# A change to a kernel

A Trainium2 kernel in Tile for eight cores. Each change is traced through the code before it is run; then its result is given, and at the end why.

## The inputs

From the reference program:

~~~python
kernel_name = 'mk_recurrent_d1_jaxref_r4_5c8bf4'
~~~

The reference program's inputs, by name, type and shape, before any split over the cores:

~~~text
L0_attn_x: bfloat16 [8, 512, 256]
L0_attn_W1q: bfloat16 [256, 256]
L0_attn_b1q: bfloat16 [256]
L0_attn_W2q: bfloat16 [256, 256]
L0_attn_b2q: bfloat16 [256]
L0_attn_W1k: bfloat16 [256, 256]
L0_attn_b1k: bfloat16 [256]
L0_attn_W2k: bfloat16 [256, 256]
L0_attn_b2k: bfloat16 [256]
L0_attn_W1v: bfloat16 [256, 256]
L0_attn_b1v: bfloat16 [256]
L0_attn_W2v: bfloat16 [256, 256]
L0_attn_b2v: bfloat16 [256]
L0_attn_ln_w: bfloat16 [256]
L0_attn_ln_b: bfloat16 [256]
L0_ffn_W1: bfloat16 [1024, 256]
L0_ffn_b1: bfloat16 [1024]
L0_ffn_W2: bfloat16 [256, 1024]
L0_ffn_b2: bfloat16 [256]
~~~

## The kernel

This version passes the check below.

~~~python
import concourse.bass as bass
from concourse import mybir
from concourse.libnrt import (
    PhysicalAddress,
    get_dma_mask_from_physical,
    logical_to_physical_core_id,
)
BF = mybir.dt.bfloat16
F32 = mybir.dt.float32
ACTF = mybir.ActivationFunctionType
ALU = mybir.AluOpType
AX = mybir.AxisListType
ENG = mybir.EngineType
P = 128
ALL = [list(range(8))]
SCALE = float(1.0 / (256.0 * 512.0) ** 0.5)
CHIP = ("core_a", "core_b", "hbm")
DIE = ("core_b", "hbm")
PIECES = [(0, 0, 128), (1, 0, 128), (2, 0, 64), (2, 64, 128), (3, 0, 64), (3, 64, 128)]
def input_shard_spec():
    return {
        "L0_attn_x": (CHIP, None, None),
        "L0_ffn_W1": (DIE, None),
        "L0_ffn_W2": (None, DIE),
        "L0_ffn_b1": (DIE,),
    }
def kernel(tc, ins, outs):
    nc = tc.nc
    out = outs[0]
    x = ins["L0_attn_x"]
    with (
        tc.sbuf_pool(name="const", bufs=1) as const,
        tc.sbuf_pool(name="work", bufs=2) as work,
        tc.psum_pool(name="ps", bufs=6) as psum,
        tc.psum_pool(name="pst", bufs=2) as psumt,
    ):
        def tile(shape, dt, name):
            return const.tile(shape, dt, name=name)
        xs = tile([P, 4, 256], BF, "xs")
        wsh = tile([P, 2, 2, 256], BF, "wsh")
        W1 = {n: tile([P, 2, 256], BF, f"w1{n}") for n in "qkv"}
        W2 = {n: tile([P, 2, 256], BF, f"w2{n}") for n in "qkv"}
        browA = tile([8, P], BF, "browA")
        browB = tile([4, P], BF, "browB")
        b2v = tile([P, 256], BF, "b2v")
        b2z = tile([P, 256], BF, "b2z")
        lnw = tile([P, 256], BF, "lnw")
        lnb = tile([P, 256], BF, "lnb")
        every = tile([5, 2], F32, "every")
        own1 = tile([P, 2, 258], BF, "own1")
        own2 = tile([P, 2, 256], BF, "own2")
        all1 = tile([P, 3, 2, 258], BF, "all1")
        all2 = tile([P, 3, 2, 256], BF, "all2")
        recv = [tile([P, 8, 256], BF, f"recv{t}") for t in range(4)]
        def row(key, r):
            return ins[key].rearrange("(k p) -> k p", p=P) if r else ins[key].rearrange("(o c) -> o c", o=1)
        def wld(key):
            return ins[key].rearrange("(k p) c -> p k c", p=P)
        nc.vector.memset(every[:], 1e-5 * 262144.0)
        with (
            tc.collective(replica_groups=ALL, shared_outs=[every[:], all1[:], all2[:]] + [r[:] for r in recv], sems=3 + len(PIECES)) as cc,
            tc.manual_schedule(engines={ENG.PE, ENG.DVE, ENG.Activation, ENG.SP, ENG.Pool}),
        ):
            def spread(parts, one):
                for arm in tc.SwitchCoreId([ENG.Pool], n=256):
                    base = arm.logical - arm.logical % 8
                    rank = arm.logical % 8
                    par = arm.node_id_4 & 1
                    mates = [rank - rank % 4 + (rank + d) % 4 for d in (1, 2, 3)]
                    phys = {r: logical_to_physical_core_id(base + r, par, trn_type="TRN2") for r in mates + [rank]}
                    pa = {r: PhysicalAddress.from_phys(phys[r], node_id=arm.node_id_4) for r in mates}
                    emask = 0xFFFF
                    for r in mates:
                        emask &= get_dma_mask_from_physical(phys[rank], phys[r])
                    for at, sem in parts:
                        if one:
                            dsts = [bass.Dst(at((rank - r) % 4), rid=pa[r].rid, pnc=pa[r].pnc, write_sem=sem.sem) for r in mates]
                            cc.remote_dma_fused([bass.RemoteDMATransfer(dma_engine_mask=emask & -emask, src=bass.Src(at(0)), dsts=dsts)])
                        else:
                            for r in mates:
                                cc.remote_dma(at((rank - r) % 4), at(0), remote_sem=sem, pid=pa[r].pnc, routing_id=pa[r].rid, dma_engine_mask=emask)
            nc.gpsimd.memset(b2z[:], 0.0)
            xr = x[0].rearrange("(t p) c -> p t c", p=P)
            nc.sync.dma_start(out=xs[:, 0:2, :], in_=xr[:, 0:2, :])
            nc.scalar.dma_start(out=xs[:, 2:4, :], in_=xr[:, 2:4, :])
            nc.sync.dma_start(out=wsh[:, 0], in_=wld("L0_ffn_W1"))
            nc.scalar.dma_start(out=wsh[:, 1], in_=wld("L0_ffn_W2"))
            nc.scalar.preload_act_table(ACTF.Gelu)
            nc.sync.dma_start(out=W1["q"][:], in_=wld("L0_attn_W1q"))
            for i, n in enumerate("qkv"):
                nc.sync.dma_start(out=browA[2 * i : 2 * i + 2, :], in_=row(f"L0_attn_b1{n}", 1))
            nc.sync.dma_start(out=W1["k"][:], in_=wld("L0_attn_W1k"))
            nc.sync.dma_start(out=browA[6:8, :], in_=row("L0_ffn_b1", 1))
            nc.sync.dma_start(out=W1["v"][:], in_=wld("L0_attn_W1v"))
            nc.sync.dma_start(out=W2["q"][:], in_=wld("L0_attn_W2q"))
            nc.sync.dma_start(out=browB[0:2, :], in_=row("L0_attn_b2q", 1))
            nc.sync.dma_start(out=W2["k"][:], in_=wld("L0_attn_W2k"))
            nc.sync.dma_start(out=browB[2:4, :], in_=row("L0_attn_b2k", 1))
            nc.sync.dma_start(out=W2["v"][:], in_=wld("L0_attn_W2v"))
            nc.sync.dma_start(out=b2v[:], in_=row("L0_attn_b2v", 0).broadcast_to([P, 256]))
            nc.sync.dma_start(out=lnw[:], in_=row("L0_attn_ln_w", 0).broadcast_to([P, 256]))
            nc.sync.dma_start(out=lnb[:], in_=row("L0_attn_ln_b", 0).broadcast_to([P, 256]))
            nc.sync.dma_start(out=b2z[0:1, :], in_=row("L0_ffn_b2", 0))
            warm = tile([P, 512], BF, "warm")
            nc.vector.memset(warm[:], 0.0)
            mhalf = tile([P, 4], F32, "mhalf")
            nc.vector.memset(mhalf[:], -0.5)
            ones = tile([P, P], F32, "ones")
            nc.vector.memset(ones[:], 1.0 / 262144.0)
            row0 = tile([P, P], BF, "row0")
            nc.gpsimd.memset(row0[:], 0.0)
            nc.gpsimd.memset(row0[0:1, :], 1.0)
            onec = tile([P, 1], F32, "onec")
            nc.vector.memset(onec[:], 1.0)
            ident = tile([P, P], BF, "ident")
            nc.gpsimd.memset(ident[:], 1.0)
            nc.gpsimd.affine_select(out=ident[:], in_=ident[:], compare_op=ALU.is_equal, fill=0.0, base=0, pattern=[[-1, P]], channel_multiplier=1)
            mask = tile([P, P], F32, "mask")
            nc.gpsimd.memset(mask[:], SCALE)
            nc.gpsimd.affine_select(out=mask[:], in_=mask[:], compare_op=ALU.is_ge, fill=0.0, base=0, pattern=[[1, P]], channel_multiplier=-1)
            def spin(n):
                for _ in range(n):
                    pw = psum.tile([P, 512], F32, name="pw", tag="ps")
                    nc.tensor.matmul(pw[:], warm[:, 0:P], warm[:], start=True, stop=True)
            st = tile([P, 4, 6], F32, "st")
            mv = tile([P, 4, 2], F32, "mv")
            ve = tile([P, 4], F32, "ve")
            rstd = tile([P, 4], F32, "rstd")
            xn = tile([P, 4, 256], BF, "xn")
            xnT = tile([P, 2, 512], BF, "xnT")
            def ln_aggr(g):
                sl = slice(2 * g, 2 * g + 2)
                for t in (2 * g, 2 * g + 1):
                    nc.vector.bn_aggr(out=mv[:, t, :], in_=st[:, t, :])
                nc.vector.tensor_scalar(out=ve[:, sl], in0=mv[:, sl, 1], scalar1=1e-5, scalar2=None, op0=ALU.add)
                nc.gpsimd.tensor_tensor(out=rstd[:, sl], in0=ve[:, sl], in1=mhalf[:, sl], op=ALU.pow)
            xnp = {}
            def ln_norm(g):
                for t in (2 * g, 2 * g + 1):
                    nc.vector.tensor_scalar(out=xn[:, t, :], in0=xs[:, t, :], scalar1=mv[:, t, 0:1], scalar2=rstd[:, t : t + 1], op0=ALU.subtract, op1=ALU.mult)
                pt = psumt.tile([P, 2, 2, P], BF, name="ptx", tag="pt")
                for t in range(2):
                    for k in range(2):
                        nc.tensor.transpose(pt[:, k, t, :], xn[:, 2 * g + t, k * P : (k + 1) * P], ident[:])
                xnp[g] = pt
            def ln_evac(g):
                nc.vector.tensor_copy(xnT[:, :, g * 256 : (g + 1) * 256], xnp[g][:].rearrange("p k t c -> p k (t c)"))
            spin(9)
            for t in (0, 1):
                nc.vector.bn_stats(out=st[:, t, :], in_=xs[:, t, :])
            ln_aggr(0)
            for t in (2, 3):
                nc.vector.bn_stats(out=st[:, t, :], in_=xs[:, t, :])
            asum = tile([P, 2], F32, "asum")
            junk = tile([P, 512], BF, "junk")
            for i in range(2):
                nc.scalar.activation(out=junk[:], in_=wsh[:, i].rearrange("p a b -> p (a b)"), func=ACTF.Abs, accum_out=asum[:, i : i + 1])
            pg = psumt.tile([1, 2], F32, name="pg", tag="pt")
            nc.tensor.matmul(pg[:], onec[:], asum[:], start=True, stop=True)
            ln_norm(0)
            ln_aggr(1)
            nc.vector.tensor_copy(every[0:1, :], pg[:])
            spread([(lambda sl: every[sl : sl + 1, :], cc.sems[0])], True)
            ln_evac(0)
            ptw = psumt.tile([P, 2, 512], BF, name="ptw", tag="pt")
            for b in range(2):
                for k in range(2):
                    nc.tensor.transpose(ptw[:, b, k * P : (k + 1) * P], wsh[:, 0, b, k * P : (k + 1) * P], ident[:])
                for k in range(2):
                    nc.tensor.transpose(ptw[:, b, 256 + k * P : 256 + (k + 1) * P], wsh[:, 1, k, b * P : (b + 1) * P], ident[:])
            wT = tile([P, 2, 512], BF, "wT")
            nc.scalar.copy(wT[:], ptw[:])
            h = {n: tile([P, 2, 512], BF, f"h{n}") for n in "qkv"}
            hp = {}
            def layer1(g, ns="qkv"):
                for n in ns:
                    for m in range(2):
                        if g == 0:
                            hp[n, m] = psum.tile([P, 512], F32, name="ps", tag="ps")
                        for k in range(2):
                            nc.tensor.matmul(hp[n, m][:, g * 256 : (g + 1) * 256], W1[n][:, k, m * P : (m + 1) * P], xnT[:, k, g * 256 : (g + 1) * 256], start=k == 0, stop=k == 1)
            layer1(0, "qk")
            ln_norm(1)
            ln_evac(1)
            layer1(0, "v")
            pbA = psumt.tile([P, 8], BF, name="pbA", tag="pt")
            nc.tensor.transpose(pbA[:], browA[:], ident[:8, :8])
            bA = tile([P, 8], F32, "bA")
            nc.vector.tensor_copy(bA[:], pbA[:])
            nc.vector.tensor_copy(own1[:, :, 256], pbA[:, 6:8])
            nc.vector.memset(own1[:, :, 257], 0.0)
            layer1(1, "q")
            pbB = psumt.tile([P, 4], BF, name="pbB", tag="pt")
            nc.tensor.transpose(pbB[:], browB[:], ident[:4, :4])
            bB = tile([P, 4], F32, "bB")
            nc.vector.tensor_copy(bB[:], pbB[:])
            cc.wait_inc(cc.sems[0], 3, acquire=[every[:]])
            pgs = psumt.tile([P, 2], F32, name="pgs", tag="pt")
            nc.tensor.matmul(pgs[:], ones[0:5, :], every[:], start=True, stop=True)
            gam = tile([P, 2], F32, "gam")
            nc.vector.reciprocal(out=gam[:], in_=pgs[:])
            for i in range(2):
                w = wT[:, :, i * 256 : (i + 1) * 256]
                nc.vector.tensor_scalar(out=w, in0=w, scalar1=gam[:, i : i + 1], scalar2=192.0, op0=ALU.mult, op1=ALU.add)
                nc.vector.tensor_scalar(out=w, in0=w, scalar1=193.0, scalar2=191.0, op0=ALU.min, op1=ALU.max)
                nc.vector.tensor_scalar(out=(own2 if i else own1)[:, :, 0:256], in0=w, scalar1=192.0, scalar2=None, op0=ALU.subtract)
            spread([(lambda sl: all1[:, sl - 1] if sl else own1[:], cc.sems[1]), (lambda sl: all2[:, sl - 1] if sl else own2[:], cc.sems[2])], False)
            layer1(1, "kv")
            for i, n in enumerate("qkv"):
                for m in range(2):
                    nc.scalar.activation(out=h[n][:, m, :], in_=hp[n, m][:], func=ACTF.Gelu, bias=bA[:, 2 * i + m : 2 * i + m + 1], scale=1.0)
            qk = {n: tile([P, 2, 512], BF, f"{n}T") for n in "qk"}
            def layer2(n, on_act):
                for m in range(2):
                    ps = psum.tile([P, 512], F32, name="ps", tag="ps")
                    for k in range(2):
                        nc.tensor.matmul(ps[:], W2[n][:, k, m * P : (m + 1) * P], h[n][:, k, :], start=k == 0, stop=k == 1)
                    b = bB[:, 2 * "qk".index(n) + m : 2 * "qk".index(n) + m + 1]
                    if m in on_act:
                        nc.scalar.activation(out=qk[n][:, m, :], in_=ps[:], func=ACTF.Identity, bias=b, scale=1.0)
                    else:
                        nc.vector.tensor_scalar(out=qk[n][:, m, :], in0=ps[:], scalar1=b, scalar2=None, op0=ALU.add)
            hf = tile([P, 8, 512], BF, "hf")
            layer2("q", ())
            pown = []
            for f in range(2):
                ps = psumt.tile([P, 512], F32, name="pown", tag="pt")
                for k in range(2):
                    nc.tensor.matmul(ps[:], own1[:, f, k * P : (k + 1) * P], xnT[:, k, :], start=k == 0, stop=k == 1)
                pown.append(ps)
            def own_relu(f):
                nc.scalar.activation(out=hf[:, f, :], in_=pown[f][:], func=ACTF.Relu, bias=own1[:, f, 256:257], scale=1.0)
            own_relu(0)
            layer2("k", (1,))
            own_relu(1)
            v = tile([P, 4, 256], BF, "v")
            for g in range(2):
                ps = psum.tile([P, 2, 256], F32, name="ps", tag="ps")
                for t in range(2):
                    tt = 2 * g + t
                    for k in range(2):
                        nc.tensor.matmul(ps[:, t, :], h["v"][:, k, tt * P : (tt + 1) * P], W2["v"][:, k, :], start=k == 0, stop=k == 1)
                nc.vector.tensor_tensor(out=v[:, 2 * g : 2 * g + 2, :], in0=ps[:], in1=b2v[:, None, :].broadcast_to([P, 2, 256]), op=ALU.add)
            sT = tile([P, 4, 512], BF, "sT")
            for j in range(4):
                w = 512 - j * P
                ps = psum.tile([P, 512], F32, name="ps", tag="ps")
                for k in range(2):
                    nc.tensor.matmul(ps[:, :w], qk["k"][:, k, j * P : (j + 1) * P], qk["q"][:, k, j * P :], start=k == 0, stop=k == 1)
                nc.vector.tensor_tensor(out=sT[:, j, j * P : (j + 1) * P], in0=ps[:, :P], in1=mask[:], op=ALU.mult)
                if w > P:
                    nc.scalar.activation(out=sT[:, j, (j + 1) * P :], in_=ps[:, P:w], func=ACTF.Copy, scale=SCALE)
            def ffn1(lo, hi, fs, on_dve=()):
                gs = slice(lo, hi)
                for f in fs:
                    w = all1[:, f // 2 - 1, f % 2]
                    ps = psum.tile([P, hi - lo], F32, name="ps", tag="ps")
                    for k in range(2):
                        nc.tensor.matmul(ps[:], w[:, k * P : (k + 1) * P], xnT[:, k, gs], start=k == 0, stop=k == 1)
                    b = w[:, 256:257]
                    if f in on_dve:
                        nc.vector.tensor_scalar(out=hf[:, f, gs], in0=ps[:], scalar1=b, scalar2=0.0, op0=ALU.add, op1=ALU.max)
                    else:
                        nc.scalar.activation(out=hf[:, f, gs], in_=ps[:], func=ACTF.Relu, bias=b, scale=1.0)
            zs = {}
            def ffn2(t):
                ps = psum.tile([P, 256], F32, name="ps", tag="ps")
                nc.tensor.matmul(ps[:], row0[:], b2z[:], start=True, stop=False)
                for f in range(8):
                    w = all2[:, f // 2 - 1, f % 2, :] if f >= 2 else own2[:, f, :]
                    nc.tensor.matmul(ps[:], hf[:, f, t * P : (t + 1) * P], w, start=False, stop=f == 7)
                zs[t] = ps
            def silu(t):
                ps = zs[t]
                zs[t] = work.tile([P, 256], BF, name="gt", tag="gt")
                nc.scalar.activation(out=zs[t][:], in_=ps[:], func=ACTF.Silu)
            def fmul(t):
                nc.vector.tensor_tensor(out=zs[t][:], in0=zs[t][:], in1=s[:, t, :], op=ALU.mult)
            def fadd(t):
                nc.vector.tensor_tensor(out=recv[t][:, 0, :], in0=zs[t][:], in1=xs[:, t, :], op=ALU.add)
            def phys_of(arm):
                base = arm.logical - arm.logical % 8
                return [logical_to_physical_core_id(base + r, arm.node_id_4 & 1, trn_type="TRN2") for r in range(8)]
            def send(arm, pieces):
                rank = arm.logical % 8
                if rank == 0:
                    return
                phys = phys_of(arm)
                pa = PhysicalAddress.from_phys(phys[0], node_id=arm.node_id_4)
                dmask = get_dma_mask_from_physical(phys[rank], phys[0])
                for t, lo, hi in pieces:
                    buf = recv[t]
                    cc.remote_dma(buf[lo:hi, rank, :], buf[lo:hi, 0, :], remote_sem=cc.sems[3 + PIECES.index((t, lo, hi))], pid=pa.pnc, routing_id=pa.rid, dma_engine_mask=dmask)
            ost = tile([P, 4, 6], F32, "ost")
            omv = tile([P, 4, 2], F32, "omv")
            ove = tile([P, 4], F32, "ove")
            orstd = tile([P, 4], F32, "orstd")
            s = tile([P, 4, 256], BF, "s")
            ops = {}
            def att(i):
                ps = (psumt if i < 2 else psum).tile([P, 256], F32, name="po", tag="pt" if i < 2 else "ps")
                ops[i] = ps
                for j in range(i + 1):
                    nc.tensor.matmul(ps[:], sT[:, j, i * P : (i + 1) * P], v[:, j, :], start=j == 0, stop=j == i)
            def obn(ts):
                for i in ts:
                    nc.vector.bn_stats(out=ost[:, i, :], in_=ops[i][:])
            def ostats(ts):
                for i in ts:
                    nc.vector.bn_aggr(out=omv[:, i, :], in_=ost[:, i, :])
                sl = slice(ts[0], ts[-1] + 1)
                nc.vector.tensor_scalar(out=ove[:, sl], in0=omv[:, sl, 1], scalar1=1e-5, scalar2=None, op0=ALU.add)
                nc.gpsimd.tensor_tensor(out=orstd[:, sl], in0=ove[:, sl], in1=mhalf[:, sl], op=ALU.pow)
                for i in ts:
                    nc.vector.scalar_tensor_tensor(out=s[:, i, :], in0=ops[i][:], scalar=omv[:, i, 0:1], in1=lnw[:], op0=ALU.subtract, op1=ALU.mult)
            def oscale(i):
                nc.vector.scalar_tensor_tensor(out=s[:, i, :], in0=s[:, i, :], scalar=orstd[:, i : i + 1], in1=lnb[:], op0=ALU.mult, op1=ALU.add)
            cc.wait_inc(cc.sems[1], 48, acquire=[all1[:]])
            ffn1(0, 256, range(2, 8), (4,))
            nc.scalar.preload_act_table(ACTF.Silu)
            for i in range(4):
                att(i)
            cc.wait_inc(cc.sems[2], 48, acquire=[all2[:]])
            ffn2(0)
            silu(0)
            obn((0, 1))
            ostats((0, 1))
            oscale(0)
            fmul(0)
            oscale(1)
            fadd(0)
            for arm in tc.SwitchCoreId([ENG.Pool], n=256):
                send(arm, PIECES[:1])
            ffn2(1)
            silu(1)
            obn((2, 3))
            fmul(1)
            ffn1(256, 512, range(2, 8))
            fadd(1)
            ostats((2, 3))
            ffn2(2)
            oscale(2)
            silu(2)
            fmul(2)
            oscale(3)
            fadd(2)
            ffn2(3)
            silu(3)
            fmul(3)
            fadd(3)
            ov = out.rearrange("b (t p) c -> t p b c", p=P)
            for arm in tc.SwitchCoreId([ENG.Pool, ENG.SP], n=256):
                send(arm, PIECES[1:])
                if arm.logical % 8 == 0:
                    inc = sum(get_dma_mask_from_physical(r, phys_of(arm)[0]).bit_count() for r in phys_of(arm)[1:])
                    for i, (t, lo, hi) in enumerate(PIECES):
                        cc.wait_inc(cc.sems[3 + i], inc, acquire=[recv[t][lo:hi]])
                        nc.sync.dma_start(out=ov[t, lo:hi], in_=recv[t][lo:hi])
~~~

## The check

Each version is built for the chip and then run in the instruction-level simulator with its race detector on. The run must end, and the outputs must be finite and agree with the reference within bounds. A version can fail by a data race, a semaphore race, a deadlock, NaN or inf, wrong values, a read of memory that it has not written, or a refusal by the build. The simulator fills memory that was never written with NaN and refuses most reads of bytes that still belong to an earlier tile. Tile gives a tile its slot at its first write; tiles of one tag take their slots in the order in which the code first writes them, while other ready work may be reordered; a deadlock over slots is found when the kernel is built. The race detector takes semaphore waits and drains, with what follows from them, as order. Queue order serves between TensorE's matmuls and transposes, except in the row-tile case below; on another engine it does not order a compute instruction's write after an earlier compute instruction's read, whatever the distance. It also counts as data races, when nothing orders them, two engines on one PSUM bank and 32-partition quadrant, reads included; two matmuls from different row tiles of one tiling mode into one bank and quadrant; and two Pool instructions in which different Q7 cores both read or both write the same 16 partitions, the cores being counted from each operand's start partition. A wait on an engine's compute instruction covers its earlier compute instructions. Most reads of SBUF or PSUM bytes last written under another tensor's name are refused, padding included.

## Change 1, to the kernel above

~~~diff
--- before.py
+++ after.py
@@ -31,8 +31,7 @@
     with (
         tc.sbuf_pool(name="const", bufs=1) as const,
         tc.sbuf_pool(name="work", bufs=2) as work,
-        tc.psum_pool(name="ps", bufs=6) as psum,
-        tc.psum_pool(name="pst", bufs=2) as psumt,
+        tc.psum_pool(name="ps", bufs=8) as psum,
     ):
         def tile(shape, dt, name):
             return const.tile(shape, dt, name=name)
@@ -40,8 +39,8 @@
         wsh = tile([P, 2, 2, 256], BF, "wsh")
         W1 = {n: tile([P, 2, 256], BF, f"w1{n}") for n in "qkv"}
         W2 = {n: tile([P, 2, 256], BF, f"w2{n}") for n in "qkv"}
-        browA = tile([8, P], BF, "browA")
-        browB = tile([4, P], BF, "browB")
+        b1 = tile([P, 6], BF, "b1")
+        b2 = tile([P, 4], BF, "b2")
         b2v = tile([P, 256], BF, "b2v")
         b2z = tile([P, 256], BF, "b2z")
         lnw = tile([P, 256], BF, "lnw")
@@ -52,8 +51,10 @@
         all1 = tile([P, 3, 2, 258], BF, "all1")
         all2 = tile([P, 3, 2, 256], BF, "all2")
         recv = [tile([P, 8, 256], BF, f"recv{t}") for t in range(4)]
-        def row(key, r):
-            return ins[key].rearrange("(k p) -> k p", p=P) if r else ins[key].rearrange("(o c) -> o c", o=1)
+        def row(key):
+            return ins[key].rearrange("(o c) -> o c", o=1)
+        def col(key):
+            return ins[key].rearrange("(k p) -> p k", p=P)
         def wld(key):
             return ins[key].rearrange("(k p) c -> p k c", p=P)
         nc.vector.memset(every[:], 1e-5 * 262144.0)
@@ -86,21 +87,18 @@
             nc.sync.dma_start(out=wsh[:, 0], in_=wld("L0_ffn_W1"))
             nc.scalar.dma_start(out=wsh[:, 1], in_=wld("L0_ffn_W2"))
             nc.scalar.preload_act_table(ACTF.Gelu)
-            nc.sync.dma_start(out=W1["q"][:], in_=wld("L0_attn_W1q"))
             for i, n in enumerate("qkv"):
-                nc.sync.dma_start(out=browA[2 * i : 2 * i + 2, :], in_=row(f"L0_attn_b1{n}", 1))
-            nc.sync.dma_start(out=W1["k"][:], in_=wld("L0_attn_W1k"))
-            nc.sync.dma_start(out=browA[6:8, :], in_=row("L0_ffn_b1", 1))
-            nc.sync.dma_start(out=W1["v"][:], in_=wld("L0_attn_W1v"))
-            nc.sync.dma_start(out=W2["q"][:], in_=wld("L0_attn_W2q"))
-            nc.sync.dma_start(out=browB[0:2, :], in_=row("L0_attn_b2q", 1))
-            nc.sync.dma_start(out=W2["k"][:], in_=wld("L0_attn_W2k"))
-            nc.sync.dma_start(out=browB[2:4, :], in_=row("L0_attn_b2k", 1))
+                nc.sync.dma_start(out=W1[n][:], in_=wld(f"L0_attn_W1{n}"))
+                nc.sync.dma_start(out=b1[:, 2 * i : 2 * i + 2], in_=col(f"L0_attn_b1{n}"))
+            nc.sync.dma_start(out=own1[:, :, 256], in_=col("L0_ffn_b1"))
+            for i, n in enumerate("qk"):
+                nc.sync.dma_start(out=W2[n][:], in_=wld(f"L0_attn_W2{n}"))
+                nc.sync.dma_start(out=b2[:, 2 * i : 2 * i + 2], in_=col(f"L0_attn_b2{n}"))
             nc.sync.dma_start(out=W2["v"][:], in_=wld("L0_attn_W2v"))
-            nc.sync.dma_start(out=b2v[:], in_=row("L0_attn_b2v", 0).broadcast_to([P, 256]))
-            nc.sync.dma_start(out=lnw[:], in_=row("L0_attn_ln_w", 0).broadcast_to([P, 256]))
-            nc.sync.dma_start(out=lnb[:], in_=row("L0_attn_ln_b", 0).broadcast_to([P, 256]))
-            nc.sync.dma_start(out=b2z[0:1, :], in_=row("L0_ffn_b2", 0))
+            nc.sync.dma_start(out=b2v[:], in_=row("L0_attn_b2v").broadcast_to([P, 256]))
+            nc.sync.dma_start(out=lnw[:], in_=row("L0_attn_ln_w").broadcast_to([P, 256]))
+            nc.sync.dma_start(out=lnb[:], in_=row("L0_attn_ln_b").broadcast_to([P, 256]))
+            nc.sync.dma_start(out=b2z[0:1, :], in_=row("L0_ffn_b2"))
             warm = tile([P, 512], BF, "warm")
             nc.vector.memset(warm[:], 0.0)
             mhalf = tile([P, 4], F32, "mhalf")
@@ -112,6 +110,7 @@
             nc.gpsimd.memset(row0[0:1, :], 1.0)
             onec = tile([P, 1], F32, "onec")
             nc.vector.memset(onec[:], 1.0)
+            nc.vector.memset(own1[:, :, 257], 0.0)
             ident = tile([P, P], BF, "ident")
             nc.gpsimd.memset(ident[:], 1.0)
             nc.gpsimd.affine_select(out=ident[:], in_=ident[:], compare_op=ALU.is_equal, fill=0.0, base=0, pattern=[[-1, P]], channel_multiplier=1)
@@ -129,110 +128,105 @@
             xn = tile([P, 4, 256], BF, "xn")
             xnT = tile([P, 2, 512], BF, "xnT")
             def ln_aggr(g):
-                sl = slice(2 * g, 2 * g + 2)
                 for t in (2 * g, 2 * g + 1):
                     nc.vector.bn_aggr(out=mv[:, t, :], in_=st[:, t, :])
-                nc.vector.tensor_scalar(out=ve[:, sl], in0=mv[:, sl, 1], scalar1=1e-5, scalar2=None, op0=ALU.add)
+            def ln_rstd(g, eng):
+                sl = slice(2 * g, 2 * g + 2)
+                eng.tensor_scalar(out=ve[:, sl], in0=mv[:, sl, 1], scalar1=1e-5, scalar2=None, op0=ALU.add)
                 nc.gpsimd.tensor_tensor(out=rstd[:, sl], in0=ve[:, sl], in1=mhalf[:, sl], op=ALU.pow)
             xnp = {}
-            def ln_norm(g):
-                for t in (2 * g, 2 * g + 1):
-                    nc.vector.tensor_scalar(out=xn[:, t, :], in0=xs[:, t, :], scalar1=mv[:, t, 0:1], scalar2=rstd[:, t : t + 1], op0=ALU.subtract, op1=ALU.mult)
-                pt = psumt.tile([P, 2, 2, P], BF, name="ptx", tag="pt")
-                for t in range(2):
-                    for k in range(2):
-                        nc.tensor.transpose(pt[:, k, t, :], xn[:, 2 * g + t, k * P : (k + 1) * P], ident[:])
-                xnp[g] = pt
-            def ln_evac(g):
-                nc.vector.tensor_copy(xnT[:, :, g * 256 : (g + 1) * 256], xnp[g][:].rearrange("p k t c -> p k (t c)"))
-            spin(9)
-            for t in (0, 1):
-                nc.vector.bn_stats(out=st[:, t, :], in_=xs[:, t, :])
-            ln_aggr(0)
-            for t in (2, 3):
-                nc.vector.bn_stats(out=st[:, t, :], in_=xs[:, t, :])
+            def ln_norm(t):
+                nc.vector.tensor_scalar(out=xn[:, t, :], in0=xs[:, t, :], scalar1=mv[:, t, 0:1], scalar2=rstd[:, t : t + 1], op0=ALU.subtract, op1=ALU.mult)
+            def ln_tr(t):
+                xnp[t] = psum.tile([P, 2, P], BF, name="ptx", tag="ps")
+                for k in range(2):
+                    nc.tensor.transpose(xnp[t][:, k, :], xn[:, t, k * P : (k + 1) * P], ident[:])
+            def ln_evac(t):
+                nc.vector.tensor_copy(xnT[:, :, t * P : (t + 1) * P], xnp[t][:])
+            spin(7)
+            ptw = psum.tile([P, 2, 512], BF, name="ptw", tag="ps")
+            for b in range(2):
+                for k in range(2):
+                    nc.tensor.transpose(ptw[:, b, k * P : (k + 1) * P], wsh[:, 0, b, k * P : (k + 1) * P], ident[:])
+            for b in range(2):
+                for k in range(2):
+                    nc.tensor.transpose(ptw[:, b, 256 + k * P : 256 + (k + 1) * P], wsh[:, 1, k, b * P : (b + 1) * P], ident[:])
             asum = tile([P, 2], F32, "asum")
             junk = tile([P, 512], BF, "junk")
             for i in range(2):
                 nc.scalar.activation(out=junk[:], in_=wsh[:, i].rearrange("p a b -> p (a b)"), func=ACTF.Abs, accum_out=asum[:, i : i + 1])
-            pg = psumt.tile([1, 2], F32, name="pg", tag="pt")
+            wT = tile([P, 2, 512], BF, "wT")
+            nc.scalar.copy(wT[:], ptw[:])
+            for t in range(2):
+                nc.vector.bn_stats(out=st[:, t, :], in_=xs[:, t, :])
+            ln_aggr(0)
+            ln_rstd(0, nc.vector)
+            for t in range(2, 4):
+                nc.vector.bn_stats(out=st[:, t, :], in_=xs[:, t, :])
+            ln_aggr(1)
+            ln_rstd(1, nc.gpsimd)
+            for t in range(2):
+                ln_norm(t)
+                ln_tr(t)
+            for t in range(2):
+                ln_evac(t)
+            pg = psum.tile([1, 2], F32, name="pg", tag="ps")
             nc.tensor.matmul(pg[:], onec[:], asum[:], start=True, stop=True)
-            ln_norm(0)
-            ln_aggr(1)
             nc.vector.tensor_copy(every[0:1, :], pg[:])
             spread([(lambda sl: every[sl : sl + 1, :], cc.sems[0])], True)
-            ln_evac(0)
-            ptw = psumt.tile([P, 2, 512], BF, name="ptw", tag="pt")
-            for b in range(2):
-                for k in range(2):
-                    nc.tensor.transpose(ptw[:, b, k * P : (k + 1) * P], wsh[:, 0, b, k * P : (k + 1) * P], ident[:])
-                for k in range(2):
-                    nc.tensor.transpose(ptw[:, b, 256 + k * P : 256 + (k + 1) * P], wsh[:, 1, k, b * P : (b + 1) * P], ident[:])
-            wT = tile([P, 2, 512], BF, "wT")
-            nc.scalar.copy(wT[:], ptw[:])
             h = {n: tile([P, 2, 512], BF, f"h{n}") for n in "qkv"}
             hp = {}
-            def layer1(g, ns="qkv"):
-                for n in ns:
-                    for m in range(2):
-                        if g == 0:
-                            hp[n, m] = psum.tile([P, 512], F32, name="ps", tag="ps")
-                        for k in range(2):
-                            nc.tensor.matmul(hp[n, m][:, g * 256 : (g + 1) * 256], W1[n][:, k, m * P : (m + 1) * P], xnT[:, k, g * 256 : (g + 1) * 256], start=k == 0, stop=k == 1)
-            layer1(0, "qk")
-            ln_norm(1)
-            ln_evac(1)
-            layer1(0, "v")
-            pbA = psumt.tile([P, 8], BF, name="pbA", tag="pt")
-            nc.tensor.transpose(pbA[:], browA[:], ident[:8, :8])
-            bA = tile([P, 8], F32, "bA")
-            nc.vector.tensor_copy(bA[:], pbA[:])
-            nc.vector.tensor_copy(own1[:, :, 256], pbA[:, 6:8])
-            nc.vector.memset(own1[:, :, 257], 0.0)
-            layer1(1, "q")
-            pbB = psumt.tile([P, 4], BF, name="pbB", tag="pt")
-            nc.tensor.transpose(pbB[:], browB[:], ident[:4, :4])
-            bB = tile([P, 4], F32, "bB")
-            nc.vector.tensor_copy(bB[:], pbB[:])
+            def layer1(n, m, lo, hi):
+                if lo == 0:
+                    hp[n, m] = psum.tile([P, 512], F32, name="ps", tag="ps")
+                for k in range(2):
+                    nc.tensor.matmul(hp[n, m][:, lo:hi], W1[n][:, k, m * P : (m + 1) * P], xnT[:, k, lo:hi], start=k == 0, stop=k == 1)
+            def gelu(n, m, lo, hi):
+                c = 2 * "qkv".index(n) + m
+                nc.scalar.activation(out=h[n][:, m, lo:hi], in_=hp[n, m][:, lo:hi], func=ACTF.Gelu, bias=b1[:, c : c + 1], scale=1.0)
+            for n in "qk":
+                for m in range(2):
+                    layer1(n, m, 0, 256)
+                    gelu(n, m, 0, 256)
+            for t in range(2, 4):
+                ln_norm(t)
+                ln_tr(t)
+            for t in range(2, 4):
+                ln_evac(t)
+            for n in "qk":
+                for m in range(2):
+                    layer1(n, m, 256, 512)
+                    gelu(n, m, 256, 512)
+            for m in range(2):
+                layer1("v", m, 0, 512)
+                gelu("v", m, 0, 512)
             cc.wait_inc(cc.sems[0], 3, acquire=[every[:]])
-            pgs = psumt.tile([P, 2], F32, name="pgs", tag="pt")
+            pgs = psum.tile([P, 2], F32, name="pgs", tag="ps")
             nc.tensor.matmul(pgs[:], ones[0:5, :], every[:], start=True, stop=True)
             gam = tile([P, 2], F32, "gam")
             nc.vector.reciprocal(out=gam[:], in_=pgs[:])
-            for i in range(2):
+            def quant(i):
                 w = wT[:, :, i * 256 : (i + 1) * 256]
                 nc.vector.tensor_scalar(out=w, in0=w, scalar1=gam[:, i : i + 1], scalar2=192.0, op0=ALU.mult, op1=ALU.add)
                 nc.vector.tensor_scalar(out=w, in0=w, scalar1=193.0, scalar2=191.0, op0=ALU.min, op1=ALU.max)
                 nc.vector.tensor_scalar(out=(own2 if i else own1)[:, :, 0:256], in0=w, scalar1=192.0, scalar2=None, op0=ALU.subtract)
-            spread([(lambda sl: all1[:, sl - 1] if sl else own1[:], cc.sems[1]), (lambda sl: all2[:, sl - 1] if sl else own2[:], cc.sems[2])], False)
-            layer1(1, "kv")
-            for i, n in enumerate("qkv"):
-                for m in range(2):
-                    nc.scalar.activation(out=h[n][:, m, :], in_=hp[n, m][:], func=ACTF.Gelu, bias=bA[:, 2 * i + m : 2 * i + m + 1], scale=1.0)
+            quant(0)
             qk = {n: tile([P, 2, 512], BF, f"{n}T") for n in "qk"}
             def layer2(n, on_act):
                 for m in range(2):
                     ps = psum.tile([P, 512], F32, name="ps", tag="ps")
                     for k in range(2):
                         nc.tensor.matmul(ps[:], W2[n][:, k, m * P : (m + 1) * P], h[n][:, k, :], start=k == 0, stop=k == 1)
-                    b = bB[:, 2 * "qk".index(n) + m : 2 * "qk".index(n) + m + 1]
+                    c = 2 * "qk".index(n) + m
                     if m in on_act:
-                        nc.scalar.activation(out=qk[n][:, m, :], in_=ps[:], func=ACTF.Identity, bias=b, scale=1.0)
+                        nc.scalar.activation(out=qk[n][:, m, :], in_=ps[:], func=ACTF.Identity, bias=b2[:, c : c + 1], scale=1.0)
                     else:
-                        nc.vector.tensor_scalar(out=qk[n][:, m, :], in0=ps[:], scalar1=b, scalar2=None, op0=ALU.add)
+                        nc.vector.tensor_scalar(out=qk[n][:, m, :], in0=ps[:], scalar1=b2[:, c : c + 1], scalar2=None, op0=ALU.add)
             hf = tile([P, 8, 512], BF, "hf")
             layer2("q", ())
-            pown = []
-            for f in range(2):
-                ps = psumt.tile([P, 512], F32, name="pown", tag="pt")
-                for k in range(2):
-                    nc.tensor.matmul(ps[:], own1[:, f, k * P : (k + 1) * P], xnT[:, k, :], start=k == 0, stop=k == 1)
-                pown.append(ps)
-            def own_relu(f):
-                nc.scalar.activation(out=hf[:, f, :], in_=pown[f][:], func=ACTF.Relu, bias=own1[:, f, 256:257], scale=1.0)
-            own_relu(0)
-            layer2("k", (1,))
-            own_relu(1)
+            layer2("k", (0, 1))
+            quant(1)
+            spread([(lambda sl: all1[:, sl - 1] if sl else own1[:], cc.sems[1]), (lambda sl: all2[:, sl - 1] if sl else own2[:], cc.sems[2])], False)
             v = tile([P, 4, 256], BF, "v")
             for g in range(2):
                 ps = psum.tile([P, 2, 256], F32, name="ps", tag="ps")
@@ -241,6 +235,11 @@
                     for k in range(2):
                         nc.tensor.matmul(ps[:, t, :], h["v"][:, k, tt * P : (tt + 1) * P], W2["v"][:, k, :], start=k == 0, stop=k == 1)
                 nc.vector.tensor_tensor(out=v[:, 2 * g : 2 * g + 2, :], in0=ps[:], in1=b2v[:, None, :].broadcast_to([P, 2, 256]), op=ALU.add)
+            for f in range(2):
+                ps = psum.tile([P, 512], F32, name="ps", tag="ps")
+                for k in range(2):
+                    nc.tensor.matmul(ps[:], own1[:, f, k * P : (k + 1) * P], xnT[:, k, :], start=k == 0, stop=k == 1)
+                nc.scalar.activation(out=hf[:, f, :], in_=ps[:], func=ACTF.Relu, bias=own1[:, f, 256:257], scale=1.0)
             sT = tile([P, 4, 512], BF, "sT")
             for j in range(4):
                 w = 512 - j * P
@@ -298,7 +297,7 @@
             s = tile([P, 4, 256], BF, "s")
             ops = {}
             def att(i):
-                ps = (psumt if i < 2 else psum).tile([P, 256], F32, name="po", tag="pt" if i < 2 else "ps")
+                ps = psum.tile([P, 256], F32, name="po", tag="ps")
                 ops[i] = ps
                 for j in range(i + 1):
                     nc.tensor.matmul(ps[:], sT[:, j, i * P : (i + 1) * P], v[:, j, :], start=j == 0, stop=j == i)
@@ -315,17 +314,19 @@
                     nc.vector.scalar_tensor_tensor(out=s[:, i, :], in0=ops[i][:], scalar=omv[:, i, 0:1], in1=lnw[:], op0=ALU.subtract, op1=ALU.mult)
             def oscale(i):
                 nc.vector.scalar_tensor_tensor(out=s[:, i, :], in0=s[:, i, :], scalar=orstd[:, i : i + 1], in1=lnb[:], op0=ALU.mult, op1=ALU.add)
+            nc.scalar.preload_act_table(ACTF.Silu)
+            att(0)
+            att(1)
+            obn((0, 1))
             cc.wait_inc(cc.sems[1], 48, acquire=[all1[:]])
-            ffn1(0, 256, range(2, 8), (4,))
-            nc.scalar.preload_act_table(ACTF.Silu)
-            for i in range(4):
-                att(i)
+            ffn1(0, 256, range(2, 8), (3, 5))
+            ostats((0, 1))
+            att(2)
+            obn((2,))
             cc.wait_inc(cc.sems[2], 48, acquire=[all2[:]])
             ffn2(0)
+            oscale(0)
             silu(0)
-            obn((0, 1))
-            ostats((0, 1))
-            oscale(0)
             fmul(0)
             oscale(1)
             fadd(0)
@@ -333,17 +334,19 @@
                 send(arm, PIECES[:1])
             ffn2(1)
             silu(1)
-            obn((2, 3))
             fmul(1)
-            ffn1(256, 512, range(2, 8))
+            ffn1(256, 384, range(2, 8), (2, 4, 6))
             fadd(1)
+            att(3)
+            obn((3,))
             ostats((2, 3))
             ffn2(2)
             oscale(2)
             silu(2)
             fmul(2)
+            ffn1(384, 512, range(2, 8), (2, 4, 6))
+            fadd(2)
             oscale(3)
-            fadd(2)
             ffn2(3)
             silu(3)
             fmul(3)
~~~

### Trace

1. Hunks in order.
   - Pools: `ps` goes from 6 to 8 buffers and `pst` is dropped, so all 8 banks sit under tag "ps".
   - `browA`/`browB` become `b1` [P,6] and `b2` [P,4], both bf16.
   - `row` loses an argument and `col` is new.
   - Bias loads become column DMAs, one of them straight into `own1[:, :, 256]`.
   - The `own1` column 257 memset moves up.
   - LayerNorm is split per tile t, with 512-byte `ptx` tiles. `ln_rstd` takes an engine.
   - `ptw` and `wT` move earlier, and spin goes from 9 to 7.
   - layer1 and Gelu run per half bank.
   - Quantisation is split in two, and the second spread moves after layer2.
   - The own-FFN matmuls move after v and use tag "ps".
   - att, obn, ostats, ffn1 and the Silu preload are reordered. ffn1's second half is cut at column 384.

2. Removed names. Does anything still use `psumt`, `browA`, `bA` or `bB`? `ptx`, `ptw`, `pg`, `pgs` and the own-FFN `ps` all read `psum.tile(... tag="ps")`, and att reads `psum.tile([P, 256], F32, name="po", tag="ps")`. The two-argument `row` calls for b2v, lnw, lnb and b2z are all rewritten. No stale name is left.

3. Bias columns. `col` gives element (p,k) = bias[k*128+p]. Column `c = 2 * "qkv".index(n) + m` holds channels m*128..m*128+127, matching the `W1[n][:, k, m * P : (m + 1) * P]` output rows. For k, m=1, c is 3, the second column of `b1[:, 2:4]`. `b2` covers q at 0..1 and k at 2..3.
   Destination `own1[:, :, 256]` is [128,2] with step 258, and its source is [128,2] with step 128. Both take partitions from dim 0. The Trainium skill's DMA page says a non-contiguous last dim lowers to one descriptor per element: slow, but lowered. That is 256 descriptors, far below 65,535 per engine. Whether the builder demands an explicit permission for such a pattern is not shown.

4. Are bf16 bias operands legal? The passing Relu already takes `bias=own1[:, f, 256:257]`, and its DVE branch takes a bf16 `scalar1=b`. The Trainium skill's VectorE page allows any 1/2/4-byte dtype for a [P,1] scalar. Gelu and Identity take the bias by the same ACTIVATE affine, so `b1[:, c : c + 1]` fits.

5. `own1` coverage before the spread. Column 256 is written by the DMA, column 257 by `nc.vector.memset(own1[:, :, 257], 0.0)`, and columns 0:256 by `quant(0)`. These are disjoint bytes under one name. The whole-tile read `own1[:]` comes after `quant(1)` in program order, so Tile's dependencies reach all three writers, the DMA included. `own2` is filled by `quant(1)`, which also precedes the spread.

6. LayerNorm. For group 0, `ve[:, 0:2]` comes from DVE. For group 1, `nc.gpsimd.tensor_scalar` reads `mv[:, 2:4, 1]`, which is SBUF and written by DVE's `bn_aggr`. The pow then reads `ve` on the same 128 partitions, starting at 0, so each Q7 core reads its own lanes. No PSUM operand reaches Pool.
   `ptx` [P,2,128] bf16 is 512 bytes, and each transpose writes 128 adjacent even-aligned elements. `ln_evac` copies [P,2,128] to `xnT[:, :, t*128:(t+1)*128]`. For t=0,1 the copies precede layer1 columns 0:256. For t=2,3 they precede columns 256:512 and all of v.

7. `ptw` is 2×512×2 = 2048 bytes, one bank. Loop order changes but the targets do not: W1 pieces land at `[:, b, 0:256]`, W2 at `[:, b, 256:512]`. `scalar.copy(wT, ptw)` follows all eight transposes, and `quant(i)` slices the same halves. Nothing accumulates there, so each transpose clearing the bank's bits loses nothing.

8. Half-bank layer1. `layer1(q,0,0,256)` closes with stop, then Gelu reads columns 0:256. Later `layer1(q,0,256,512)` starts again in the same bank. Could that start spoil the first half? The PSUM page says `first_mm` clears bits and not data, and the first group is already complete. Could PE's write meet ACT's read in one bank? Gelu comes first in program order on the same tile, and Tile serialises same-bank pairs of two engines. The second Gelu reads only its own half. v runs 0:512 in one bank, and both its k terms accumulate. Every column of h is written before layer2 and v.

9. PSUM slots, run by hand. Spin takes 7 and `ptw` the eighth. `ptx0`, `ptx1`, `pg` reuse spin slots with no readers outstanding. Four hp tiles (q0,q1,k0,k1) stay live across `ptx2` and `ptx3`: 6 live. After the evacuations the second-half Gelus free hp, then v takes two, then `pgs`. Layer2, v, own-FFN and score tiles each have readers immediately after them.
   For the tail, `att(0)` and `att(1)` hold 2 until `ostats((0, 1))`, which is written after six ffn1 tiles: 2+6 = 8, and each ffn1 tile is released by its own Relu anyway. `att(2)` holds 1 until `ostats((2, 3))`. Between lie ffn2(0), ffn2(1), six ffn1 tiles and att(3); ffn2's two tiles go with their silu. No tile waits on an instruction written after the tile that needs its slot, so a slot cycle does not form.

10. Cross-core order. `spread(... cc.sems[0])` precedes `wait_inc(cc.sems[0], 3`. The moved spread of sems 1 and 2 precedes both 48 waits, and neither layer2, v nor own FFN needs remote data. Increment counts and masks are untouched. `all1` is first read in ffn1 after its acquire, `all2` in ffn2 after its own. `every` keeps its writers.

11. Tail reads.
    - `ffn1(256, 384)` precedes `ffn2(2)`, which reads hf columns 256:384. `ffn1(384, 512)` precedes `ffn2(3)`. f=0,1 come full width from the own-FFN block.
    - `obn((2,))` and `obn((3,))` both precede `ostats((2, 3))`.
    - `oscale(0..3)` each precede the fmul of that t.
    - `gt` has two slots: silu(2) needs fadd(0), silu(3) needs fadd(1), both earlier.
    - `fadd(0)` precedes the first send, and all fadds precede `send(arm, PIECES[1:])`.

12. Is the early `preload_act_table(ACTF.Silu)` harmful to later Relus? Relu is filler in every set by the ScalarE page, and the base already ran Relu between silu calls. The last Gelu is well before it. `own1`'s Relu and the score Copy also precede it.

13. Weighing. No order, slot, value or coverage fault was found. The riskiest new access is the DMA into `own1[:, :, 256]` beside the memset and the quantised columns. For the send's read of `own1[:]` it is closed by the spread coming after all three writers. What remains is a possible builder refusal of the element-wise DMA patterns, which no printed line supports. The forecast is that the version passes.

Verdict before the run: it passes the check (chance of passing: 84 in 100).

### Result

The version passed the check.

## Why change 1 passed

A near version read memory that it had not written, or went out of bounds:

~~~text
concourse.bass_interp.WorkerFailure: Worker process crashed during simulation: 5 (exit code 1), 6 (exit code 1), 7 (exit code 1), 8 (exit code 1)
Worker 5 raised RuntimeError: Attempt to read data for sbuf tensor own2_119 (id: 22) accessed memory that's uninitialized
(The other workers' errors are in this exception's `raised`, and on stderr.)
~~~

From that version to this one:

~~~diff
--- before.py
+++ after.py
@@ -212,5 +212,4 @@
                 nc.vector.tensor_scalar(out=(own2 if i else own1)[:, :, 0:256], in0=w, scalar1=192.0, scalar2=None, op0=ALU.subtract)
             quant(0)
-            spread([(lambda sl: all1[:, sl - 1] if sl else own1[:], cc.sems[1]), (lambda sl: all2[:, sl - 1] if sl else own2[:], cc.sems[2])], False)
             qk = {n: tile([P, 2, 512], BF, f"{n}T") for n in "qk"}
             def layer2(n, on_act):
@@ -228,4 +227,5 @@
             layer2("k", (0, 1))
             quant(1)
+            spread([(lambda sl: all1[:, sl - 1] if sl else own1[:], cc.sems[1]), (lambda sl: all2[:, sl - 1] if sl else own2[:], cc.sems[2])], False)
             v = tile([P, 4, 256], BF, "v")
             for g in range(2):
~~~

The easiest place to break was the push of the quantised weights. Change 1 splits the old `for i in range(2)` quantisation into `quant(0)` and `quant(1)`, with `layer2` between them, while one `spread` call still sends both `own1[:]` and `own2[:]`.

`own2` has a single writer: the last instruction of `quant(1)`, `out=(own2 if i else own1)[:, :, 0:256]`. Tile takes dependencies from the order in which the code traces accesses. A read traced before the only write therefore does not wait for it.

The near version had `spread` directly after `quant(0)`. Worker 5 reported `own2_119` as "uninitialized", the expected symptom. Workers 6 to 8 crashed too, but their messages are not printed. The message names the tensor, not the reading instruction; it is the `own2[:]` source in `spread`, since only that call moves in the diff and the one other reader, `ffn2`, is written after `quant(1)` in both versions. In this version `spread` follows `quant(1)`, so the send waits for the write.

`own1[:]` was already covered in both orders: columns 0:256 by `quant(0)`, 256 by the bias DMA, 257 by the memset. The later push costs no correctness, because `all1` and `all2` are read only after `cc.wait_inc(cc.sems[1], 48, ...)` and `cc.wait_inc(cc.sems[2], 48, ...)`, whose `acquire` holds those reads.

On a chip. No chip run of this version is shown, and a pass in the simulator leaves that open.

The trace in hindsight. The forecast was right. Step 5 decided it: `own2` is filled by `quant(1)`, which precedes the spread. Step 13 ranked the DMA into `own1[:, :, 256]` as riskiest; the near version's run shows the exposed buffer was `own2`, which step 13 does not cover: its "all three writers" are those of `own1`, and the near version's spread came after them too.

Step 10 is false in "neither layer2, v nor own FFN needs remote data". The own FFN multiplies by `own1`, scaled by `gam`, which comes from `every` with three mates' sums after `cc.wait_inc(cc.sems[0], 3, ...)`. It needs no data of `sems[1]` or `sems[2]`.

The pass settles the doubt of steps 3 and 13: the build accepted the element-wise bias DMAs.

To carry over. When a loop that fills several buffers is split and one send still ships all of them, check that the send is written below the last writer of each buffer, since Tile does not make a read wait for a write that is traced after it.
